# A change to a kernel

A Trainium2 kernel in Tile for eight cores. Each change is traced through the code before it is run; then its result is given, and at the end why.

## The inputs

From the reference program:

~~~python
kernel_name = 'mk_seq_postln_d1_jaxref_r8_65a276'
~~~

The reference program's inputs, by name, type and shape, before any split over the cores:

~~~text
L0_attn_hidden: bfloat16 [8, 256, 128]
L0_attn_W_in: bfloat16 [128, 1028]
L0_attn_dt_bias: bfloat16 [4]
L0_attn_A_log: bfloat16 [4]
L0_attn_norm_weight: bfloat16 [256]
L0_attn_W_out: bfloat16 [256, 128]
L0_ffn_shared_w1: bfloat16 [128, 512]
L0_ffn_shared_b1: bfloat16 [512]
L0_ffn_shared_w2: bfloat16 [512, 128]
L0_ffn_shared_b2: bfloat16 [128]
L0_ffn_router_w: bfloat16 [128, 8]
L0_ffn_router_b: bfloat16 [8]
L0_ffn_exp_w1: bfloat16 [8, 128, 512]
L0_ffn_exp_b1: bfloat16 [8, 512]
L0_ffn_exp_w2: bfloat16 [8, 512, 128]
L0_ffn_exp_b2: bfloat16 [8, 128]
~~~

## The kernel

This version passes the check below.

~~~python
import ml_dtypes
import numpy as np
from concourse import mybir
BF = mybir.dt.bfloat16
F32 = mybir.dt.float32
I32 = mybir.dt.int32
ACT = mybir.ActivationFunctionType
ALU = mybir.AluOpType
ENG = mybir.EngineType
PI = float(np.pi)
def input_shard_spec():
    return {"L0_attn_hidden": (("core_a", "core_b", "hbm"), None, None)}
def kernel(tc, ins, outs):
    nc = tc.nc
    out = outs[0]
    g = lambda n: ins[n]
    hid, W_in = g("L0_attn_hidden"), g("L0_attn_W_in")
    PE, ACTE, DVE, POOL, SP = nc.tensor, nc.scalar, nc.vector, nc.gpsimd, nc.sync
    u = np.arange(128)
    tri_np = (u[:, None] <= u[None, :]).astype(np.float32)
    mask_np = np.where(u[None, :] < u[:, None], -1e30, 0.0)
    hsel_np = (u[:, None] // 32 == np.arange(4)[None, :]).astype(np.float32)
    cb_np = np.concatenate([tri_np, np.ones((128, 128)), mask_np, hsel_np], axis=1)
    invf = (1.0 / 10000.0 ** (np.arange(32, dtype=np.float32) / 32)) / (2 * np.pi)
    cf_np = np.tile(invf, 4)[:, None].astype(np.float32).view(ml_dtypes.bfloat16)
    cb_d = nc.inline_tensor(np.concatenate([cb_np.astype(ml_dtypes.bfloat16), cf_np], axis=1), name="cb_const")
    with (
        tc.sbuf_pool(name="w", bufs=1) as wp,
        tc.sbuf_pool(name="a", bufs=1) as ap,
        tc.sbuf_pool(name="hs", bufs=4) as hsp,
        tc.psum_pool(name="ps", bufs=1) as ps,
        tc.manual_schedule(engines={ENG.Activation, ENG.DVE, ENG.PE, ENG.Pool, ENG.SP}),
    ):
        TT, TS, STT = DVE.tensor_tensor, DVE.tensor_scalar, DVE.scalar_tensor_tensor
        act, mm = ACTE.activation, PE.matmul
        def T(shape, dt, name):
            return ap.tile(shape, dt, name=name)
        def W(shape, name):
            return wp.tile(shape, BF, name=name)
        def P(shape, dt, name, tag):
            return ps.tile(shape, dt, name=name, tag=tag)
        x = W([128, 2, 128], "x")
        SP.dma_start(out=x[:], in_=hid[0].rearrange("(c p) d -> p c d", p=128))
        cb = W([128, 390], "cb")
        win = W([128, 516], "win")
        win2 = W([128, 512], "win2")
        ACTE.dma_start(out=win[:], in_=W_in[:, 512:1028])
        SP.dma_start(out=win2[:], in_=W_in[:, 0:512])
        SP.dma_start(out=cb[:], in_=cb_d[:, :])
        ACTE.preload_act_table_set("natural_log_exp_and_others")
        identb = W([128, 128], "identb")
        POOL.memset(identb[:], 1.0)
        POOL.affine_select(out=identb[:], in_=identb[:], pattern=[[-1, 128]], compare_op=ALU.is_equal, fill=0.0, base=0, channel_multiplier=1)
        dtb = W([1, 4], "dtb")
        POOL.dma_start(out=dtb[:], in_=g("L0_attn_dt_bias")[None, :])
        alog = W([128, 4], "alog")
        POOL.dma_start(out=alog[:], in_=g("L0_attn_A_log")[None, :].to_broadcast([128, 4]))
        consts = {}
        for nm, v in (("mhalf", -0.5), ("halfpi", PI / 2), ("eps6", 1e-6), ("eps5", 1e-5)):
            t = wp.tile([128, 1], F32, name=nm)
            POOL.memset(t[:], v)
            consts[nm] = t
        mhalf, halfpi, eps6, eps5 = (consts[k] for k in ("mhalf", "halfpi", "eps6", "eps5"))
        w1t = [W([128, 1, 512], "w1s"), W([128, 4, 512], "w1a"), W([128, 4, 512], "w1b")]
        wr = [W([128, 1, 512], "wrs"), W([128, 4, 512], "wra"), W([128, 4, 512], "wrb")]
        srcs = [g("L0_ffn_shared_w1")[None, :, :], g("L0_ffn_exp_w1")[0:4], g("L0_ffn_exp_w1")[4:8]]
        bsrc = [g("L0_ffn_shared_b1")[None, :], g("L0_ffn_exp_b1")[0:4], g("L0_ffn_exp_b1")[4:8]]
        w2t = [W([128, 1, 4, 128], "w2s"), W([128, 4, 4, 128], "w2a"), W([128, 4, 4, 128], "w2b")]
        w2src = [g("L0_ffn_shared_w2")[None, :, :], g("L0_ffn_exp_w2")[0:4], g("L0_ffn_exp_w2")[4:8]]
        wout = W([128, 2, 128], "wout")
        nw = W([128, 2], "nw")
        rwp = W([128, 8], "rwp")
        rwr = W([128, 8], "rwr")
        b2 = W([9, 128], "b2")
        def load_w1(k):
            n = srcs[k].shape[0]
            SP.dma_start(out=w1t[k][0:127], in_=srcs[k][:, 0:127, :].rearrange("e d f -> d e f"))
            SP.dma_start(out=wr[k][:], in_=srcs[k][:, 127, :][None, :, :].to_broadcast([128, n, 512]))
            SP.dma_start(out=w1t[k][127:128], in_=bsrc[k][None, :, :])
        load_w1(0)
        load_w1(1)
        SP.dma_start(out=wout[:], in_=g("L0_attn_W_out").rearrange("(c p) d -> p c d", p=128))
        SP.dma_start(out=nw[:], in_=g("L0_attn_norm_weight").rearrange("(c p) -> p c", p=128))
        SP.dma_start(out=rwp[0:127, :], in_=g("L0_ffn_router_w")[0:127, :])
        SP.dma_start(out=rwr[:], in_=g("L0_ffn_router_w")[127:128, :].to_broadcast([128, 8]))
        SP.dma_start(out=rwp[127:128, :], in_=g("L0_ffn_router_b")[None, :])
        SP.dma_start(out=w2t[0][:], in_=w2src[0].rearrange("e (p j) d -> p e j d", j=4))
        load_w1(2)
        for k in (1, 2):
            SP.dma_start(out=w2t[k][:], in_=w2src[k].rearrange("e (p j) d -> p e j d", j=4))
        SP.dma_start(out=b2[0:8, :], in_=g("L0_ffn_exp_b2")[:, :])
        SP.dma_start(out=b2[8:9, :], in_=g("L0_ffn_shared_b2")[None, :])
        def w1v(e):
            return w1t[0][:, 0, :] if e == 0 else w1t[1 + (e - 1) // 4][:, (e - 1) % 4, :]
        def w2v(e):
            return w2t[0][:, 0] if e == 0 else w2t[1 + (e - 1) // 4][:, (e - 1) % 4]
        def fold(e):
            k, i = (0, 0) if e == 0 else (1 + (e - 1) // 4, (e - 1) % 4)
            eng = DVE if e == 8 else POOL
            eng.tensor_tensor(out=w1t[k][0:127, i, :], in0=w1t[k][0:127, i, :], in1=wr[k][0:127, i, :], op=ALU.subtract)
        tri256, trib = cb[:, 0:256], cb[:, 0:128]
        onesb, maskb, hsel = cb[:, 128:256], cb[:, 256:384], cb[:, 384:388]
        cf = cb[:, 388:390].bitcast(F32)
        ones_row = W([1, 128], "ones_row")
        DVE.memset(ones_row[:], 1.0)
        xT = T([128, 258], BF, "xT")
        DVE.memset(xT[:, 256:258], 0.0)
        x1T = [T([128, 128], BF, f"x1T_{c}") for c in range(2)]
        for c in range(2):
            DVE.memset(x1T[c][96:128, :], 1.0)
        mvx, mx2 = [], []
        def xstats(c):
            st = T([128, 6], F32, f"stx{c}")
            DVE.bn_stats(out=st[:], in_=x[:, c, :])
            mv = T([128, 2], F32, f"mvx{c}")
            DVE.bn_aggr(out=mv[:], in_=st[:])
            m2 = T([128, 1], F32, f"mx2{c}")
            TS(out=m2[:], in0=mv[:, 0:1], scalar1=2.0, scalar2=None, op0=ALU.mult)
            mvx.append(mv)
            mx2.append(m2)
        xt_ps = P([128, 256], BF, "xt_ps", "b0")
        for c in range(2):
            PE.transpose(xt_ps[:, c * 128:(c + 1) * 128], x[:, c, :], identb[:])
        DVE.tensor_copy(out=xT[:, 0:256], in_=xt_ps[:])
        xstats(0)
        dt_ps = P([128, 2, 2, 4], F32, "dt_ps", "b1")
        for sh in range(2):
            for c in range(2):
                mm(dt_ps[:, sh, c, :], lhsT=xT[:, sh + c * 128: sh + c * 128 + 128], rhs=win[:, 512:516],
                   start=(sh == 0 and c == 0), stop=False, skip_group_check=True)
        mm(dt_ps[:], lhsT=ones_row[:], rhs=dtb[0:1, None, None, :].to_broadcast([1, 2, 2, 4]), start=False, stop=True, skip_group_check=True)
        pb = P([128, 2, 256], F32, "pb", "b3")
        pc = P([128, 2, 256], F32, "pc", "b4")
        px = P([128, 2, 256], F32, "px", "b5")
        pz = P([128, 2, 256], F32, "pz", "b6")
        for eo in range(2):
            mm(pb[:, eo, :], lhsT=win[:, eo:256:2], rhs=xT[:, 0:256], start=True, stop=True)
        for eo in range(2):
            mm(pc[:, eo, :], lhsT=win[:, 256 + eo:512:2], rhs=xT[:, 0:256], start=True, stop=True)
        for c in range(2):
            mm(pz[:, c, :], lhsT=win2[:, c * 128:(c + 1) * 128], rhs=xT[:, 0:256], start=True, stop=True)
        vm = T([128, 2, 2, 4], F32, "vm")
        TS(out=vm[:], in0=dt_ps[:], scalar1=40.0, scalar2=None, op0=ALU.min)
        ee = T([128, 2, 2, 4], F32, "ee")
        act(ee[:], vm[:], ACT.Exp)
        ll = T([128, 2, 2, 4], F32, "ll")
        act(ll[:], ee[:], ACT.Ln, bias=1.0)
        eA = T([128, 4], F32, "eA")
        act(eA[:], alog[:], ACT.Exp)
        ACTE.preload_act_table_set("silu_and_others")
        dth = T([128, 2, 4], BF, "dth")
        TT(out=dth[:], in0=dt_ps[:, 0], in1=ll[:, 0], op=ALU.max)
        dt = T([128, 2, 2, 4], F32, "dt")
        TT(out=dt[:], in0=dt_ps[:], in1=ll[:], op=ALU.max)
        dtl = T([128, 2, 4], BF, "dtl")
        TT(out=dtl[:], in0=dt[:, 0], in1=dth[:], op=ALU.subtract)
        eAb = eA[:, None, :].to_broadcast([128, 2, 4])
        dta = T([128, 2, 4], BF, "dta")
        STT(out=dta[:], in0=dt[:, 0], scalar=-1.0, in1=eAb, op0=ALU.mult, op1=ALU.mult)
        ndta = T([128, 2, 4], BF, "ndta")
        TT(out=ndta[:], in0=dt[:, 0], in1=eAb, op=ALU.mult)
        cum = [P([128, 128], F32, f"cum{c}", ["b2", "b0"][c]) for c in range(2)]
        for c in range(2):
            steps = [(t, b) for t in (dth, dtl) for b in range(c + 1)]
            for n, (t, b) in enumerate(steps):
                for h in range(4):
                    mm(cum[c][32 * h:32 * h + 32, :], lhsT=t[:, b, h:h + 1].to_broadcast([128, 32]), rhs=(trib if b == c else onesb),
                       start=(n == 0), stop=(n == len(steps) - 1), skip_group_check=True, tile_position=(0, 32 * h))
        bc = T([128, 2, 4, 128], BF, "bc")
        DVE.tensor_copy(out=bc[:, :, 0:2, :].rearrange("p c e t -> p e c t"), in_=pb[:].rearrange("p e (c t) -> p e c t", c=2))
        act(bc[:, :, 2:4, :].rearrange("p c e t -> p e c t"), pc[:].rearrange("p e (c t) -> p e c t", c=2), ACT.Copy)
        sz = T([128, 2, 256], BF, "sz")
        act(sz[:], pz[:], ACT.Silu)
        sn = [T([128, 128], BF, f"sn{c}") for c in range(2)]
        cs = [T([128, 128], BF, f"cs{c}") for c in range(2)]
        S2PI = 2 * PI * (1 - 2.0 ** -22)
        ki = [T([128, 128], I32, f"ki{c}") for c in range(2)]
        fr = [T([128, 128], F32, f"fr{c}") for c in range(2)]
        fa = [T([128, 128], F32, f"fa{c}") for c in range(2)]
        for c in range(2):
            TS(out=ki[c][:], in0=cum[c][:], scalar1=cf, scalar2=None, op0=ALU.mult)
        for c in range(2):
            STT(out=fr[c][:], in0=cum[c][:], scalar=cf, in1=ki[c][:], op0=ALU.mult, op1=ALU.subtract)
            act(sn[c][:], fr[c][:], ACT.Sin, scale=S2PI)
            STT(out=fa[c][:], in0=fr[c][:], scalar=-1.0, in1=fr[c][:], op0=ALU.mult, op1=ALU.max)
            act(cs[c][:], fa[c][:], ACT.Sin, scale=-S2PI, bias=halfpi[:, 0:1])
        ACTE.preload_act_table_set("natural_log_exp_and_others")
        for c in range(2):
            mm(px[:, c, :], lhsT=xT[:, c * 128:(c + 1) * 128], rhs=win2[:, 256:512], start=True, stop=True)
        D = T([128, 3, 4, 128], BF, "D")
        q_ps = P([128, 2, 4], F32, "q_ps", "b2")
        prod = T([128, 2, 2, 128], BF, "prod")
        def decay(k, tag):
            sb, tb = ((0, 0), (0, 1), (1, 1))[k]
            da = P([128, 4, 128], F32, f"da{k}", tag)
            steps = [(trib, ndta[:, sb, :, None].to_broadcast([128, 4, 128]))]
            if sb == tb:
                steps.append((identb[:], maskb[:, None, :].to_broadcast([128, 4, 128])))
            else:
                steps.append((onesb, dta[:, sb, :, None].to_broadcast([128, 4, 128])))
            for n, (l, r) in enumerate(steps):
                mm(da[:], lhsT=l, rhs=r, start=(n == 0), stop=False, skip_group_check=True)
            for h in range(4):
                mm(da[:, h, :], lhsT=dta[:, tb, h:h + 1].to_broadcast([128, 128]), rhs=trib, start=False, stop=(h == 3), skip_group_check=True)
            return da
        def rope_products(c):
            p1 = T([128, 4, 128], BF, f"p1_{c}")
            p2 = T([128, 4, 128], BF, f"p2_{c}")
            TT(out=p2[:], in0=bc[:, c], in1=sn[c][:, None, :].to_broadcast([128, 4, 128]), op=ALU.mult)
            TT(out=p1[:], in0=bc[:, c], in1=cs[c][:, None, :].to_broadcast([128, 4, 128]), op=ALU.mult)
            return p1, p2
        er = T([128, 2, 2, 128], BF, "er")
        orr = T([128, 2, 2, 128], BF, "orr")
        def rope_sums(c, p1, p2):
            TT(out=er[:, c], in0=p1[:, 0::2, :], in1=p2[:, 1::2, :], op=ALU.subtract)
            TT(out=orr[:, c], in0=p2[:, 0::2, :], in1=p1[:, 1::2, :], op=ALU.add)
        def qprod():
            for c in range(2):
                POOL.tensor_tensor(out=prod[:, c], in0=bc[:, c, 0:2, :], in1=bc[:, c, 2:4, :], op=ALU.mult)
            for c in range(2):
                for eo in range(2):
                    mm(q_ps[:, c, :], lhsT=prod[:, c, eo, :], rhs=hsel, start=(c == 0 and eo == 0), stop=(eo == 1), skip_group_check=True)
        whh = T([128, 2, 4], F32, "whh")
        gq = T([128, 2, 4], F32, "gq")
        xw = T([128, 2, 4, 64], BF, "xw")
        xg = T([128, 2, 4, 64], BF, "xg")
        def weigh(c, dst, wt):
            TT(out=dst[:, c], in0=px[:, c, :].rearrange("p (h q) -> p h q", h=4), in1=wt[:, c, :, None].to_broadcast([128, 4, 64]), op=ALU.mult)
        da0 = decay(0, "b7")
        fold(0)
        qprod()
        da1 = decay(1, "b0")
        POOL.tensor_tensor(out=whh[:], in0=dt[:, 0], in1=dt[:, 1], op=ALU.add)
        POOL.tensor_scalar(out=whh[:], in0=whh[:], scalar1=0.5, scalar2=None, op0=ALU.mult)
        pA = rope_products(0)
        rope_sums(0, *pA)
        STT(out=gq[:], in0=q_ps[:], scalar=-0.5, in1=dt[:, 1], op0=ALU.mult, op1=ALU.mult)
        pB = rope_products(1)
        M = T([128, 3, 4, 128], BF, "M")
        s = [P([128, 3, 128], F32, f"s{h}", ["b3", "b4", "b6", "b1"][h]) for h in range(4)]
        def scores(sb, t0, t1, col):
            for k, t in enumerate((er, orr)):
                for h in range(4):
                    rs = slice(32 * h, 32 * h + 32)
                    mm(s[h][:, col:col + t1 - t0, :], lhsT=t[rs, sb, 0, :], rhs=t[rs, t0:t1, 1, :], start=(k == 0), stop=(k == 1), skip_group_check=True, tile_position=(32 * h, 0))
        fold(1)
        scores(0, 0, 1, 0)
        weigh(0, xw, whh)
        weigh(0, xg, gq)
        act(D[:, 0], da0[:], ACT.Exp)
        act(D[:, 1], da1[:], ACT.Exp)
        yT = [P([128, 2, 128], F32, f"yT{c}", ["b7", "b5"][c]) for c in range(2)]
        def y_first(c):
            for pr in range(2):
                mm(yT[c][:, pr, :], lhsT=xg[:, c, 2 * pr:2 * pr + 2, :], rhs=identb[:], start=(pr == 0), stop=False, skip_group_check=True)
        def y_add(c, blk, sb, h, stop):
            po = slice(64 * (h % 2), 64 * (h % 2) + 64)
            mm(yT[c][po, h // 2, :], lhsT=xw[:, sb, h, :], rhs=M[:, blk, h, :], start=False, stop=stop, skip_group_check=True)
        da2 = decay(2, "b2")
        act(D[:, 2], da2[:], ACT.Exp)
        y_first(0)
        for h in range(4):
            TT(out=M[:, 0, h, :], in0=s[h][:, 0, :], in1=D[:, 0, h, :], op=ALU.mult)
        for h in range(4):
            y_add(0, 0, 0, h, True)
        nwf = wp.tile([128, 2], F32, name="nwf")
        POOL.tensor_copy(out=nwf[:], in_=nw[:])
        wo = W([128, 2, 128], "wo")
        for k in range(2):
            act(wo[:, k, :], wout[:, k, :], ACT.Copy, scale=nwf[:, k:k + 1])
        fold(2)
        MB = lambda h: TT(out=M[:, 1:3, h, :], in0=s[h][:, 1:3, :], in1=D[:, 1:3, h, :], op=ALU.mult)
        yg = [T([128, 2, 128], BF, f"yg{c}") for c in range(2)]
        sq = [T([128, 2, 128], BF, f"sq{c}") for c in range(2)]
        o_ps = [P([128, 128], F32, f"o{c}", ["b0", "b5"][c]) for c in range(2)]
        ss_ps = [P([128, 1], F32, f"ss{c}", ["b2", "b1"][c]) for c in range(2)]
        small = lambda nm: T([128, 1], F32, nm)
        r1 = [T([128, 128], F32, f"r1{c}") for c in range(2)]
        x1b = [T([128, 128], BF, f"x1b{c}") for c in range(2)]
        def gate(c):
            TT(out=yg[c][:], in0=yT[c][:], in1=sz[:, :, c * 128:(c + 1) * 128], op=ALU.mult)
        def oproj(c):
            for k in range(2):
                mm(o_ps[c][:], lhsT=yg[c][:, k, :], rhs=wo[:, k, :], start=(k == 0), stop=(k == 1))
        def sumsq(c):
            for k in range(2):
                mm(ss_ps[c][:], lhsT=sq[c][:, k, :], rhs=onesb[:, 0:1], start=(k == 0), stop=(k == 1))
        def rsqrt_act(src, scale, eps, nm):
            l, r = small("l" + nm), small("r" + nm)
            act(l[:], src, ACT.Ln, scale=scale, bias=eps[:, 0:1])
            act(r[:], l[:], ACT.Exp, scale=-0.5)
            return r
        def rsqrt_pool(src, scale, eps, nm):
            l, r = small("l" + nm), small("r" + nm)
            TS(out=l[:], in0=src, scalar1=scale, scalar2=eps, op0=ALU.mult, op1=ALU.add)
            POOL.tensor_tensor(out=r[:], in0=l[:], in1=mhalf[:], op=ALU.pow)
            return r
        def stats(src, nm):
            st, mv = T([128, 6], F32, f"st{nm}"), T([128, 2], F32, f"mv{nm}")
            DVE.bn_stats(out=st[:], in_=src)
            DVE.bn_aggr(out=mv[:], in_=st[:])
            return mv
        def norm(out_, src, mv, r):
            TS(out=out_, in0=src, scalar1=mv[:, 0:1], scalar2=r[:, 0:1], op0=ALU.subtract, op1=ALU.mult)
        def ostats(c):
            mvo = stats(o_ps[c][:], f"o{c}")
            junk = T([128, 128], BF, f"junk{c}")
            sxo = small(f"sxo{c}")
            STT(out=junk[:], in0=o_ps[c][:], scalar=2.0 / 128, in1=x[:, c, :], op0=ALU.mult, op1=ALU.mult, accum_out=sxo[:])
            nc2 = small(f"nc2{c}")
            STT(out=nc2[:], in0=mvo[:, 0:1], scalar=mx2[c][:, 0:1], in1=sxo[:], op0=ALU.mult, op1=ALU.subtract)
            return mvo, nc2
        def varsum(c, r, mvo, nc2):
            t1, var = small(f"t1{c}"), small(f"var{c}")
            STT(out=t1[:], in0=mvo[:, 1:2], scalar=r[:, 0:1], in1=nc2[:], op0=ALU.mult, op1=ALU.subtract)
            STT(out=var[:], in0=t1[:], scalar=r[:, 0:1], in1=mvx[c][:, 1:2], op0=ALU.mult, op1=ALU.add)
            return var
        def resid(c, r, mvo):
            STT(out=r1[c][:], in0=o_ps[c][:], scalar=r[:, 0:1], in1=x[:, c], op0=ALU.mult, op1=ALU.add)
            m = small(f"m1{c}")
            STT(out=m[:], in0=mvo[:, 0:1], scalar=r[:, 0:1], in1=mvx[c][:, 0:1], op0=ALU.mult, op1=ALU.add)
            return m
        fill_n = [0]
        def fill(n, tag):
            f = P([128, 512], F32, f"fill{fill_n[0]}", tag)
            fill_n[0] += 1
            for _ in range(n):
                mm(f[:], lhsT=identb[:], rhs=win2[:], start=True, stop=True)
        def tr(c, tag):
            xp = P([128, 128], BF, f"x1t{c}", tag)
            PE.transpose(xp[:], x1b[c][:], identb[:])
            DVE.tensor_copy(out=x1T[c][0:127, :], in_=xp[0:127, :])
        fill(2, "b2")
        TT(out=er[:, 1], in0=pB[0][:, 0::2, :], in1=pB[1][:, 1::2, :], op=ALU.subtract)
        gate(0)
        act(sq[0][:], yg[0][:], ACT.Square)
        TT(out=orr[:, 1], in0=pB[1][:, 0::2, :], in1=pB[0][:, 1::2, :], op=ALU.add)
        oproj(0)
        scores(0, 1, 2, 1)
        sumsq(0)
        scores(1, 1, 2, 2)
        rr = rsqrt_act(ss_ps[0][:], 1.0 / 256, eps6, "ra")
        mvo = ostats(0)
        weigh(1, xw, whh)
        var = varsum(0, rr, *mvo)
        m1 = resid(0, rr, mvo[0])
        rr = rsqrt_act(var[:], 1.0, eps5, "la")
        ACTE.preload_act_table_set("gelu_and_others")
        fill(6, "b2")
        MB(0)
        TS(out=x1b[0][:], in0=r1[0][:], scalar1=m1[:, 0:1], scalar2=rr[:, 0:1], op0=ALU.subtract, op1=ALU.mult)
        MB(1)
        tr(0, "b2")
        weigh(1, xg, gq)
        MB(2)
        MB(3)
        fold(3)
        fold(4)
        POOL.tensor_tensor(out=rwp[0:127, :], in0=rwp[0:127, :], in1=rwr[0:127, :], op=ALU.subtract)
        for e in (5, 6, 7):
            fold(e)
        acc = [T([128, 128], F32, f"acc{c}") for c in range(2)]
        every = [wp.tile([64, 8, 256], BF, name=f"every{c}") for c in range(2)]
        items = [(c, e) for c in range(2) for e in range(9)]
        hts = {}
        cbn, cbb = {}, {}
        ybank = {}
        def ffn1(i):
            c, e = items[i]
            hp = P([128, 4, 128], F32, f"h_{c}_{e}", ["b3", "b4", "b6"][i % 3])
            for j in range(4):
                mm(hp[:, j, :], lhsT=w1v(e)[:, j::4], rhs=x1T[c][:], start=True, stop=True)
            ht = hsp.tile([128, 4, 128], BF, name=f"ht_{c}_{e}", tag="ht")
            act(ht[:], hp[:], ACT.Gelu)
            hts[i] = ht
        def ffn2(i):
            c, e = items[i]
            if i == 17:
                ybank[0] = P([128, 2, 128], F32, f"y_{i}", "b5")
            elif i % 2 == 0:
                ybank[0] = P([128, 2, 128], F32, f"y_{i}", ["b7", "b2", "b1"][(i // 2) % 3])
            yp = ybank[0][:, i % 2, :]
            ht = hts.pop(i)
            for j in range(4):
                mm(yp, lhsT=ht[:, j, :], rhs=w2v(e)[:, j, :], start=(j == 0), stop=(j == 3))
            def add():
                if e == 0:
                    TT(out=acc[c][:], in0=yp, in1=x1b[c][:], op=ALU.add)
                else:
                    STT(out=acc[c][:], in0=yp, scalar=cbn[c][:, e - 1:e], in1=acc[c][:], op0=ALU.mult, op1=ALU.add)
            return add
        def router1(c):
            lg = P([128, 8], F32, f"lg{c}", "b0")
            mm(lg[:], lhsT=x1T[c][:], rhs=rwp[:], start=True, stop=True)
            mx = T([128, 8], F32, f"mx{c}")
            DVE.max(out=mx[:], in_=lg[:])
            df = T([128, 8], F32, f"df{c}")
            TS(out=df[:], in0=lg[:], scalar1=mx[:, 0:1], scalar2=None, op0=ALU.subtract)
            th = T([128, 8], F32, f"th{c}")
            act(th[:], df[:], ACT.Tanh, scale=0.5)
            return lg, mx, th
        def router2(c, lg, mx, th):
            om = T([128, 8], F32, f"om{c}")
            zz, se, dn, rc = small(f"zz{c}"), small(f"se{c}"), small(f"dn{c}"), small(f"rc{c}")
            ex = T([128, 8], F32, f"ex{c}")
            em = T([128, 8], F32, f"em{c}")
            cn = T([128, 8], F32, f"cn{c}")
            cx = T([128, 9], BF, f"cx{c}")
            cbn[c], cbb[c] = cn, cx
            POOL.memset(cx[:, 8:9], 1.0)
            TS(out=om[:], in0=th[:], scalar1=-1.0, scalar2=1.0, op0=ALU.mult, op1=ALU.add)
            yield
            DVE.reciprocal(out=om[:], in_=om[:])
            yield
            STT(out=ex[:], in0=th[:], scalar=1.0, in1=om[:], op0=ALU.add, op1=ALU.mult, accum_out=zz[:])
            yield
            STT(out=em[:], in0=lg[:], scalar=mx[:, 1:2], in1=ex[:], op0=ALU.is_ge, op1=ALU.mult, accum_out=se[:])
            yield
            STT(out=dn[:], in0=zz[:], scalar=1e-9, in1=se[:], op0=ALU.mult, op1=ALU.add)
            yield
            DVE.reciprocal(out=rc[:], in_=dn[:])
            yield
            TS(out=cn[:], in0=em[:], scalar1=rc[:, 0:1], scalar2=None, op0=ALU.mult)
            TS(out=cx[:, 0:8], in0=em[:], scalar1=rc[:, 0:1], scalar2=None, op0=ALU.mult)
            yield
        ct = [T([9, 128], BF, f"ct{c}") for c in range(2)]
        def bias2a(c):
            ctp = P([9, 128], BF, f"ctp{c}", "b0")
            PE.transpose(ctp[:], cbb[c][:], identb[:])
            DVE.tensor_copy(out=ct[c][:], in_=ctp[:])
        def bias2b(c):
            by = P([128, 128], F32, f"by{c}", "b0")
            mm(by[:], lhsT=ct[c][:], rhs=b2[:], start=True, stop=True)
            TT(out=acc[c][:], in0=by[:], in1=acc[c][:], op=ALU.add)
        mine = [T([128, 128], BF, f"mine{c}") for c in range(2)]
        def send(c):
            with tc.collective(replica_groups=[list(range(8))], shared_outs=[every[c][:]], sems=1) as col:
                (recv,) = col.sems
                col.remote_dma_broadcast_einops(every[c][:], mine[c][:], remote_sem=recv, repeat="R (a b) f -> S a R (b f)", sizes={"b": 2})
                col.wait_inc(recv, 16, acquire=[every[c][:]])
            SP.dma_start(out=out[:, c * 128:(c + 1) * 128, :].rearrange("r (a b) d -> a r (b d)", b=2), in_=every[c][:])
        adds = {}
        st = {}
        def step(i):
            if i + 2 < len(items):
                ffn1(i + 2)
            adds[i] = ffn2(i)
        ffn1(0)
        ffn1(1)
        lmt = router1(0)
        r2 = router2(0, *lmt)
        y_first(1)
        for h in range(4):
            y_add(1, 1, 0, h, False)
            y_add(1, 2, 1, h, True)
        gate(1)
        TT(out=sq[1][:], in0=yg[1][:], in1=yg[1][:], op=ALU.mult)
        step(0)
        oproj(1)
        sumsq(1)
        xstats(1)
        next(r2)
        rr = rsqrt_pool(ss_ps[1][:], 1.0 / 256, 1e-6, "rb")
        next(r2)
        mvo = ostats(1)
        next(r2)
        step(1)
        next(r2)
        next(r2)
        next(r2)
        var = varsum(1, rr, *mvo)
        next(r2)
        rr2 = rsqrt_pool(var[:], 1.0, 1e-5, "lb")
        m1 = resid(1, rr, mvo[0])
        adds[0]()
        adds[1]()
        step(2)
        TS(out=x1b[1][:], in0=r1[1][:], scalar1=m1[:, 0:1], scalar2=rr2[:, 0:1], op0=ALU.subtract, op1=ALU.mult)
        step(3)
        step(4)
        tr(1, "b5")
        fold(8)
        adds[2]()
        adds[3]()
        step(5)
        lmt = router1(1)
        r2 = router2(1, *lmt)
        adds[4]()
        next(r2)
        step(6)
        next(r2)
        adds[5]()
        next(r2)
        next(r2)
        bias2a(0)
        step(7)
        bias2b(0)
        next(r2)
        adds[6]()
        next(r2)
        adds[7]()
        next(r2)
        step(8)
        step(9)
        adds[8]()
        mv = stats(acc[0][:], "fa")
        adds[9]()
        rr = rsqrt_pool(mv[:, 1:2], 1.0, 1e-5, "fa")
        step(10)
        bias2a(1)
        step(11)
        bias2b(1)
        adds[10]()
        norm(mine[0][:], acc[0][:], mv, rr)
        send(0)
        adds[11]()
        for i in (12, 14):
            step(i)
            step(i + 1)
            adds[i]()
            adds[i + 1]()
        ACTE.preload_act_table_set("natural_log_exp_and_others")
        step(16)
        step(17)
        adds[16]()
        adds[17]()
        mv = stats(acc[1][:], "fb")
        rr = rsqrt_act(mv[:, 1:2], 1.0, eps5, "fb")
        norm(mine[1][:], acc[1][:], mv, rr)
        send(1)
~~~

## The check

Each version is built for the chip and then run in the instruction-level simulator with its race detector on. The run must end, and the outputs must be finite and agree with the reference within bounds. A version can fail by a data race, a semaphore race, a deadlock, NaN or inf, wrong values, a read of memory that it has not written, or a refusal by the build. The simulator fills memory that was never written with NaN and refuses most reads of bytes that still belong to an earlier tile. Tile gives a tile its slot at its first write; tiles of one tag take their slots in the order in which the code first writes them, while other ready work may be reordered; a deadlock over slots is found when the kernel is built. The race detector takes semaphore waits and drains, with what follows from them, as order. Queue order serves between TensorE's matmuls and transposes, except in the row-tile case below; on another engine it does not order a compute instruction's write after an earlier compute instruction's read, whatever the distance. It also counts as data races, when nothing orders them, two engines on one PSUM bank and 32-partition quadrant, reads included; two matmuls from different row tiles of one tiling mode into one bank and quadrant; and two Pool instructions in which different Q7 cores both read or both write the same 16 partitions, the cores being counted from each operand's start partition. A wait on an engine's compute instruction covers its earlier compute instructions. Most reads of SBUF or PSUM bytes last written under another tensor's name are refused, padding included.

## Change 1, to the kernel above

~~~diff
--- before.py
+++ after.py
@@ -62,42 +62,33 @@
             consts[nm] = t
         mhalf, halfpi, eps6, eps5 = (consts[k] for k in ("mhalf", "halfpi", "eps6", "eps5"))
         w1t = [W([128, 1, 512], "w1s"), W([128, 4, 512], "w1a"), W([128, 4, 512], "w1b")]
-        wr = [W([128, 1, 512], "wrs"), W([128, 4, 512], "wra"), W([128, 4, 512], "wrb")]
-        srcs = [g("L0_ffn_shared_w1")[None, :, :], g("L0_ffn_exp_w1")[0:4], g("L0_ffn_exp_w1")[4:8]]
-        bsrc = [g("L0_ffn_shared_b1")[None, :], g("L0_ffn_exp_b1")[0:4], g("L0_ffn_exp_b1")[4:8]]
         w2t = [W([128, 1, 4, 128], "w2s"), W([128, 4, 4, 128], "w2a"), W([128, 4, 4, 128], "w2b")]
+        w1src = [g("L0_ffn_shared_w1")[None, :, :], g("L0_ffn_exp_w1")[0:4], g("L0_ffn_exp_w1")[4:8]]
         w2src = [g("L0_ffn_shared_w2")[None, :, :], g("L0_ffn_exp_w2")[0:4], g("L0_ffn_exp_w2")[4:8]]
         wout = W([128, 2, 128], "wout")
         nw = W([128, 2], "nw")
-        rwp = W([128, 8], "rwp")
-        rwr = W([128, 8], "rwr")
+        rw = W([128, 8], "rw")
+        rb = W([1, 8], "rb")
         b2 = W([9, 128], "b2")
-        def load_w1(k):
-            n = srcs[k].shape[0]
-            SP.dma_start(out=w1t[k][0:127], in_=srcs[k][:, 0:127, :].rearrange("e d f -> d e f"))
-            SP.dma_start(out=wr[k][:], in_=srcs[k][:, 127, :][None, :, :].to_broadcast([128, n, 512]))
-            SP.dma_start(out=w1t[k][127:128], in_=bsrc[k][None, :, :])
-        load_w1(0)
-        load_w1(1)
+        b1 = W([128, 9, 128], "b1")
         SP.dma_start(out=wout[:], in_=g("L0_attn_W_out").rearrange("(c p) d -> p c d", p=128))
         SP.dma_start(out=nw[:], in_=g("L0_attn_norm_weight").rearrange("(c p) -> p c", p=128))
-        SP.dma_start(out=rwp[0:127, :], in_=g("L0_ffn_router_w")[0:127, :])
-        SP.dma_start(out=rwr[:], in_=g("L0_ffn_router_w")[127:128, :].to_broadcast([128, 8]))
-        SP.dma_start(out=rwp[127:128, :], in_=g("L0_ffn_router_b")[None, :])
-        SP.dma_start(out=w2t[0][:], in_=w2src[0].rearrange("e (p j) d -> p e j d", j=4))
-        load_w1(2)
-        for k in (1, 2):
-            SP.dma_start(out=w2t[k][:], in_=w2src[k].rearrange("e (p j) d -> p e j d", j=4))
+        SP.dma_start(out=w1t[1][:], in_=w1src[1].rearrange("e d f -> d e f"))
+        SP.dma_start(out=b1[0:128:32, 1:9, :], in_=g("L0_ffn_exp_b1").rearrange("e (j p) -> j e p", j=4))
+        SP.dma_start(out=b1[0:128:32, 0, :], in_=g("L0_ffn_shared_b1").rearrange("(j p) -> j p", j=4))
+        SP.dma_start(out=rw[:], in_=g("L0_ffn_router_w")[:, :])
+        SP.dma_start(out=rb[:], in_=g("L0_ffn_router_b")[None, :])
+        SP.dma_start(out=w2t[1][:], in_=w2src[1].rearrange("e (j p) d -> p e j d", j=4))
+        SP.dma_start(out=w1t[2][:], in_=w1src[2].rearrange("e d f -> d e f"))
+        SP.dma_start(out=w2t[2][:], in_=w2src[2].rearrange("e (j p) d -> p e j d", j=4))
+        SP.dma_start(out=w1t[0][:], in_=w1src[0].rearrange("e d f -> d e f"))
+        SP.dma_start(out=w2t[0][:], in_=w2src[0].rearrange("e (j p) d -> p e j d", j=4))
         SP.dma_start(out=b2[0:8, :], in_=g("L0_ffn_exp_b2")[:, :])
         SP.dma_start(out=b2[8:9, :], in_=g("L0_ffn_shared_b2")[None, :])
         def w1v(e):
             return w1t[0][:, 0, :] if e == 0 else w1t[1 + (e - 1) // 4][:, (e - 1) % 4, :]
         def w2v(e):
             return w2t[0][:, 0] if e == 0 else w2t[1 + (e - 1) // 4][:, (e - 1) % 4]
-        def fold(e):
-            k, i = (0, 0) if e == 0 else (1 + (e - 1) // 4, (e - 1) % 4)
-            eng = DVE if e == 8 else POOL
-            eng.tensor_tensor(out=w1t[k][0:127, i, :], in0=w1t[k][0:127, i, :], in1=wr[k][0:127, i, :], op=ALU.subtract)
         tri256, trib = cb[:, 0:256], cb[:, 0:128]
         onesb, maskb, hsel = cb[:, 128:256], cb[:, 256:384], cb[:, 384:388]
         cf = cb[:, 388:390].bitcast(F32)
@@ -106,8 +97,6 @@
         xT = T([128, 258], BF, "xT")
         DVE.memset(xT[:, 256:258], 0.0)
         x1T = [T([128, 128], BF, f"x1T_{c}") for c in range(2)]
-        for c in range(2):
-            DVE.memset(x1T[c][96:128, :], 1.0)
         mvx, mx2 = [], []
         def xstats(c):
             st = T([128, 6], F32, f"stx{c}")
@@ -123,6 +112,7 @@
             PE.transpose(xt_ps[:, c * 128:(c + 1) * 128], x[:, c, :], identb[:])
         DVE.tensor_copy(out=xT[:, 0:256], in_=xt_ps[:])
         xstats(0)
+        xstats(1)
         dt_ps = P([128, 2, 2, 4], F32, "dt_ps", "b1")
         for sh in range(2):
             for c in range(2):
@@ -203,17 +193,15 @@
             for h in range(4):
                 mm(da[:, h, :], lhsT=dta[:, tb, h:h + 1].to_broadcast([128, 128]), rhs=trib, start=False, stop=(h == 3), skip_group_check=True)
             return da
-        def rope_products(c):
-            p1 = T([128, 4, 128], BF, f"p1_{c}")
-            p2 = T([128, 4, 128], BF, f"p2_{c}")
-            TT(out=p2[:], in0=bc[:, c], in1=sn[c][:, None, :].to_broadcast([128, 4, 128]), op=ALU.mult)
-            TT(out=p1[:], in0=bc[:, c], in1=cs[c][:, None, :].to_broadcast([128, 4, 128]), op=ALU.mult)
-            return p1, p2
+        p1 = [T([128, 4, 128], BF, f"p1_{c}") for c in range(2)]
+        p2 = [T([128, 4, 128], BF, f"p2_{c}") for c in range(2)]
+        def rope_product(eng, c, dst, w):
+            eng.tensor_tensor(out=dst[c][:], in0=bc[:, c], in1=w[c][:, None, :].to_broadcast([128, 4, 128]), op=ALU.mult)
         er = T([128, 2, 2, 128], BF, "er")
         orr = T([128, 2, 2, 128], BF, "orr")
-        def rope_sums(c, p1, p2):
-            TT(out=er[:, c], in0=p1[:, 0::2, :], in1=p2[:, 1::2, :], op=ALU.subtract)
-            TT(out=orr[:, c], in0=p2[:, 0::2, :], in1=p1[:, 1::2, :], op=ALU.add)
+        def rope_sums(eng, c):
+            eng.tensor_tensor(out=er[:, c], in0=p1[c][:, 0::2, :], in1=p2[c][:, 1::2, :], op=ALU.subtract)
+            eng.tensor_tensor(out=orr[:, c], in0=p2[c][:, 0::2, :], in1=p1[c][:, 1::2, :], op=ALU.add)
         def qprod():
             for c in range(2):
                 POOL.tensor_tensor(out=prod[:, c], in0=bc[:, c, 0:2, :], in1=bc[:, c, 2:4, :], op=ALU.mult)
@@ -227,15 +215,19 @@
         def weigh(c, dst, wt):
             TT(out=dst[:, c], in0=px[:, c, :].rearrange("p (h q) -> p h q", h=4), in1=wt[:, c, :, None].to_broadcast([128, 4, 64]), op=ALU.mult)
         da0 = decay(0, "b7")
-        fold(0)
+        wo = W([128, 2, 128], "wo")
+        POOL.tensor_tensor(out=wo[:], in0=wout[:], in1=nw[:, :, None].to_broadcast([128, 2, 128]), op=ALU.mult)
         qprod()
         da1 = decay(1, "b0")
         POOL.tensor_tensor(out=whh[:], in0=dt[:, 0], in1=dt[:, 1], op=ALU.add)
         POOL.tensor_scalar(out=whh[:], in0=whh[:], scalar1=0.5, scalar2=None, op0=ALU.mult)
-        pA = rope_products(0)
-        rope_sums(0, *pA)
+        rope_product(DVE, 0, p2, sn)
+        rope_product(DVE, 0, p1, cs)
+        rope_product(POOL, 1, p1, cs)
+        rope_sums(DVE, 0)
         STT(out=gq[:], in0=q_ps[:], scalar=-0.5, in1=dt[:, 1], op0=ALU.mult, op1=ALU.mult)
-        pB = rope_products(1)
+        rope_product(DVE, 1, p2, sn)
+        rope_sums(POOL, 1)
         M = T([128, 3, 4, 128], BF, "M")
         s = [P([128, 3, 128], F32, f"s{h}", ["b3", "b4", "b6", "b1"][h]) for h in range(4)]
         def scores(sb, t0, t1, col):
@@ -243,7 +235,6 @@
                 for h in range(4):
                     rs = slice(32 * h, 32 * h + 32)
                     mm(s[h][:, col:col + t1 - t0, :], lhsT=t[rs, sb, 0, :], rhs=t[rs, t0:t1, 1, :], start=(k == 0), stop=(k == 1), skip_group_check=True, tile_position=(32 * h, 0))
-        fold(1)
         scores(0, 0, 1, 0)
         weigh(0, xw, whh)
         weigh(0, xg, gq)
@@ -263,12 +254,6 @@
             TT(out=M[:, 0, h, :], in0=s[h][:, 0, :], in1=D[:, 0, h, :], op=ALU.mult)
         for h in range(4):
             y_add(0, 0, 0, h, True)
-        nwf = wp.tile([128, 2], F32, name="nwf")
-        POOL.tensor_copy(out=nwf[:], in_=nw[:])
-        wo = W([128, 2, 128], "wo")
-        for k in range(2):
-            act(wo[:, k, :], wout[:, k, :], ACT.Copy, scale=nwf[:, k:k + 1])
-        fold(2)
         MB = lambda h: TT(out=M[:, 1:3, h, :], in0=s[h][:, 1:3, :], in1=D[:, 1:3, h, :], op=ALU.mult)
         yg = [T([128, 2, 128], BF, f"yg{c}") for c in range(2)]
         sq = [T([128, 2, 128], BF, f"sq{c}") for c in range(2)]
@@ -329,39 +314,37 @@
         def tr(c, tag):
             xp = P([128, 128], BF, f"x1t{c}", tag)
             PE.transpose(xp[:], x1b[c][:], identb[:])
-            DVE.tensor_copy(out=x1T[c][0:127, :], in_=xp[0:127, :])
+            DVE.tensor_copy(out=x1T[c][:], in_=xp[:])
         fill(2, "b2")
-        TT(out=er[:, 1], in0=pB[0][:, 0::2, :], in1=pB[1][:, 1::2, :], op=ALU.subtract)
+        for h in range(4):
+            act(xw[:, 1, h, :], px[:, 1, 64 * h:64 * h + 64], ACT.Copy, scale=whh[:, 1, h:h + 1])
+        scores(0, 1, 2, 1)
+        scores(1, 1, 2, 2)
         gate(0)
         act(sq[0][:], yg[0][:], ACT.Square)
-        TT(out=orr[:, 1], in0=pB[1][:, 0::2, :], in1=pB[0][:, 1::2, :], op=ALU.add)
         oproj(0)
-        scores(0, 1, 2, 1)
         sumsq(0)
-        scores(1, 1, 2, 2)
+        MB(0)
         rr = rsqrt_act(ss_ps[0][:], 1.0 / 256, eps6, "ra")
         mvo = ostats(0)
-        weigh(1, xw, whh)
         var = varsum(0, rr, *mvo)
         m1 = resid(0, rr, mvo[0])
         rr = rsqrt_act(var[:], 1.0, eps5, "la")
         ACTE.preload_act_table_set("gelu_and_others")
         fill(6, "b2")
-        MB(0)
+        MB(1)
+        MB(2)
         TS(out=x1b[0][:], in0=r1[0][:], scalar1=m1[:, 0:1], scalar2=rr[:, 0:1], op0=ALU.subtract, op1=ALU.mult)
-        MB(1)
+        weigh(1, xg, gq)
         tr(0, "b2")
-        weigh(1, xg, gq)
-        MB(2)
         MB(3)
-        fold(3)
-        fold(4)
-        POOL.tensor_tensor(out=rwp[0:127, :], in0=rwp[0:127, :], in1=rwr[0:127, :], op=ALU.subtract)
-        for e in (5, 6, 7):
-            fold(e)
+        y_first(1)
+        for h in range(4):
+            y_add(1, 1, 0, h, False)
+            y_add(1, 2, 1, h, True)
         acc = [T([128, 128], F32, f"acc{c}") for c in range(2)]
         every = [wp.tile([64, 8, 256], BF, name=f"every{c}") for c in range(2)]
-        items = [(c, e) for c in range(2) for e in range(9)]
+        items = [(c, e) for c in range(2) for e in (1, 2, 3, 4, 5, 6, 7, 8, 0)]
         hts = {}
         cbn, cbb = {}, {}
         ybank = {}
@@ -369,7 +352,9 @@
             c, e = items[i]
             hp = P([128, 4, 128], F32, f"h_{c}_{e}", ["b3", "b4", "b6"][i % 3])
             for j in range(4):
-                mm(hp[:, j, :], lhsT=w1v(e)[:, j::4], rhs=x1T[c][:], start=True, stop=True)
+                mm(hp[:, j, :], lhsT=b1[32 * j:32 * j + 1, e, :], rhs=onesb[32 * j:32 * j + 1, :], start=(j == 0), stop=False, skip_group_check=True, tile_position=(32 * j, 0))
+            for j in range(4):
+                mm(hp[:, j, :], lhsT=w1v(e)[:, j * 128:(j + 1) * 128], rhs=x1T[c][:], start=False, stop=True, skip_group_check=True)
             ht = hsp.tile([128, 4, 128], BF, name=f"ht_{c}_{e}", tag="ht")
             act(ht[:], hp[:], ACT.Gelu)
             hts[i] = ht
@@ -381,17 +366,23 @@
                 ybank[0] = P([128, 2, 128], F32, f"y_{i}", ["b7", "b2", "b1"][(i // 2) % 3])
             yp = ybank[0][:, i % 2, :]
             ht = hts.pop(i)
+            if e == 0:
+                mm(yp, lhsT=ct[c][:], rhs=b2[:], start=True, stop=False, skip_group_check=True)
+                mm(yp, lhsT=identb[:], rhs=x1b[c][:], start=False, stop=False, skip_group_check=True)
             for j in range(4):
-                mm(yp, lhsT=ht[:, j, :], rhs=w2v(e)[:, j, :], start=(j == 0), stop=(j == 3))
+                mm(yp, lhsT=ht[:, j, :], rhs=w2v(e)[:, j, :], start=(j == 0 and e > 0), stop=(j == 3), skip_group_check=True)
             def add():
                 if e == 0:
-                    TT(out=acc[c][:], in0=yp, in1=x1b[c][:], op=ALU.add)
+                    TT(out=acc[c][:], in0=yp, in1=acc[c][:], op=ALU.add)
+                elif e == 1:
+                    TS(out=acc[c][:], in0=yp, scalar1=cbn[c][:, 0:1], scalar2=None, op0=ALU.mult)
                 else:
                     STT(out=acc[c][:], in0=yp, scalar=cbn[c][:, e - 1:e], in1=acc[c][:], op0=ALU.mult, op1=ALU.add)
             return add
         def router1(c):
             lg = P([128, 8], F32, f"lg{c}", "b0")
-            mm(lg[:], lhsT=x1T[c][:], rhs=rwp[:], start=True, stop=True)
+            mm(lg[:], lhsT=ones_row[:], rhs=rb[:], start=True, stop=False)
+            mm(lg[:], lhsT=x1T[c][:], rhs=rw[:], start=False, stop=True)
             mx = T([128, 8], F32, f"mx{c}")
             DVE.max(out=mx[:], in_=lg[:])
             df = T([128, 8], F32, f"df{c}")
@@ -428,10 +419,6 @@
             ctp = P([9, 128], BF, f"ctp{c}", "b0")
             PE.transpose(ctp[:], cbb[c][:], identb[:])
             DVE.tensor_copy(out=ct[c][:], in_=ctp[:])
-        def bias2b(c):
-            by = P([128, 128], F32, f"by{c}", "b0")
-            mm(by[:], lhsT=ct[c][:], rhs=b2[:], start=True, stop=True)
-            TT(out=acc[c][:], in0=by[:], in1=acc[c][:], op=ALU.add)
         mine = [T([128, 128], BF, f"mine{c}") for c in range(2)]
         def send(c):
             with tc.collective(replica_groups=[list(range(8))], shared_outs=[every[c][:]], sems=1) as col:
@@ -449,52 +436,45 @@
         ffn1(1)
         lmt = router1(0)
         r2 = router2(0, *lmt)
-        y_first(1)
-        for h in range(4):
-            y_add(1, 1, 0, h, False)
-            y_add(1, 2, 1, h, True)
         gate(1)
         TT(out=sq[1][:], in0=yg[1][:], in1=yg[1][:], op=ALU.mult)
+        oproj(1)
         step(0)
-        oproj(1)
         sumsq(1)
-        xstats(1)
-        next(r2)
         rr = rsqrt_pool(ss_ps[1][:], 1.0 / 256, 1e-6, "rb")
         next(r2)
         mvo = ostats(1)
         next(r2)
         step(1)
-        next(r2)
-        next(r2)
         next(r2)
         var = varsum(1, rr, *mvo)
         next(r2)
         rr2 = rsqrt_pool(var[:], 1.0, 1e-5, "lb")
         m1 = resid(1, rr, mvo[0])
+        next(r2)
+        next(r2)
+        next(r2)
         adds[0]()
-        adds[1]()
         step(2)
         TS(out=x1b[1][:], in0=r1[1][:], scalar1=m1[:, 0:1], scalar2=rr2[:, 0:1], op0=ALU.subtract, op1=ALU.mult)
+        adds[1]()
         step(3)
         step(4)
         tr(1, "b5")
-        fold(8)
         adds[2]()
         adds[3]()
         step(5)
+        bias2a(0)
         lmt = router1(1)
         r2 = router2(1, *lmt)
         adds[4]()
         next(r2)
+        adds[5]()
+        next(r2)
+        next(r2)
         step(6)
         next(r2)
-        adds[5]()
-        next(r2)
-        next(r2)
-        bias2a(0)
         step(7)
-        bias2b(0)
         next(r2)
         adds[6]()
         next(r2)
@@ -506,13 +486,12 @@
         mv = stats(acc[0][:], "fa")
         adds[9]()
         rr = rsqrt_pool(mv[:, 1:2], 1.0, 1e-5, "fa")
+        POOL.tensor_scalar(out=mine[0][:], in0=acc[0][:], scalar1=mv[:, 0:1], scalar2=rr[:, 0:1], op0=ALU.subtract, op1=ALU.mult)
+        send(0)
         step(10)
+        step(11)
         bias2a(1)
-        step(11)
-        bias2b(1)
         adds[10]()
-        norm(mine[0][:], acc[0][:], mv, rr)
-        send(0)
         adds[11]()
         for i in (12, 14):
             step(i)
~~~

### Trace

1. The diff, hunk by hunk.
 - Weights: `wr`, `rwr`, `load_w1` and `fold` go. `rw`, `rb` [1,8] and `b1` [128,9,128] arrive. `w1t` and `w2t` now load in (j p) order.
 - The `x1T` memset to 1.0 goes, and `xstats(1)` moves up.
 - `p1`/`p2` become lists, and chunk 1 of the rope work is split between DVE and POOL.
 - `wo` is now one POOL product; `nwf` and its ACT copies go.
 - `tr` copies 128 partitions. `xw[:,1]` is written by ACT from `px` (b5). `scores`, `MB` and `y_first(1)` move.
 - `items` puts expert 0 last.
 - `ffn1` opens each `hp` bank (b3/b4/b6) with four K=1 bias matmuls.
 - `ffn2` adds two matmuls for e == 0, and `add` starts `acc` at e == 1.
 - `router1` adds a bias matmul. `bias2b` goes, `norm(mine[0][:], acc[0][:], mv, rr)` gives way to a `POOL.tensor_scalar`, and the `next(r2)`, `oproj(1)` and `send(0)` positions change.

2. Loads: are all bytes that are read written first? `b1[0:128:32, 1:9, :]` writes partitions 0, 32, 64, 96 for e = 1..8, and the next DMA writes e = 0 there. The reader `b1[32*j:32*j+1, e, :]` touches exactly those four rows. The destination steps partitions in dim 0, which is where the Trainium skill says a DMA takes its partition from. `w1t`, `rw` and `rb` are filled whole. `w1v(e)[:, j*128:(j+1)*128]` agrees with `(j p)` in `w2t`: for j = 3, columns 384..511 on both sides.

3. `x1T` without the memset: `tr` now writes `x1T[c][:]`, all 128 partitions by 128 columns, from a transpose that fills the whole of `xp`. The shift by the last row is gone from weights, router and `x1T` together, so the algebra is consistent.

4. Pool work: `wo`, `rope_product(POOL, 1, p1, cs)` and `rope_sums(POOL, 1)` have SBUF operands only, and every operand starts at partition 0. Each Q7 core therefore works on its own 16 partitions. `rope_sums(POOL,1)` reads `p2[1]` from DVE, and that is a cross-engine dependency which gets a semaphore. No PSUM operand reaches POOL: `mine[0]` is made from `acc[0]`, `mv` and `rr`, all in SBUF.

5. ACT's `xw[:, 1, h, :]` reads `px[:, 1, 64h:64h+64]` in b5, and DVE's `weigh(1, xg, gq)` reads the same bank. Could the two meet? Accesses by two engines to one bank within one tensor are serialised by dependency tracking. `yT1` (b5) is first written in `y_first(1)`, which follows both reads in code order and needs `xg[:,1]` anyway.

6. Slots and queue order. b3, b4 and b6 pass from `s0..s2` to `hp` after `MB(0..2)`, which precede `ffn1(0)`. b0 runs `o0`, `lg0`, `ctp0`, `lg1`, `ctp1`: `lg0` is last read at the fourth `next(r2)`, before `bias2a(0)`; `lg1` is released before `bias2a(1)`. b1 goes `s3`, `ss1`, `y_4`, with `ss1` read by `rsqrt_pool` before `step(4)`. b5 goes `yT1`, `o1`, `x1t1`, `y_17`. Is any first write placed ahead of the previous tile's last reader? None of these is, so no cycle shows.

7. Router generator: seven yields. First pass: one after `rr`, one after `mvo`, one after `step(1)`, one after `varsum`, then three, making seven before `adds[0]()`. Second pass: 1, 2 and 3, one after `step(6)`, one after `step(7)`, one after `adds[6]`, one after `adds[7]`, again seven. So `cn` is ready for `adds[0]`, and `cn[1]` for `adds[9]`.

8. `ffn2` for e == 0: i = 8 uses half 0 of its bank, and the first matmul's start clears the bits of the whole bank. i = 9 takes half 1 afterwards, with a start of its own, when half 0 is complete. i = 17 has its own tile. `ct[0]` is written by `bias2a(0)` after `step(5)`, ahead of `step(8)`. These matmuls have K = 9 and K = 128, both at row 0, and carry no explicit `tile_position`. `add` at e == 1 writes `acc` whole before later terms read it, and the residual enters through `identb` times `x1b`.

9. `ffn1` bias matmuls, run by hand for i = 0: c = 0, e = 1, `hp` in b3, 4*128*4 = 2048 bytes, one whole bank.
 - j = 0: `b1[0:1]` with `onesb[0:1]`, `tile_position=(0, 0)`, writes columns 0..127, start=True.
 - j = 1: partition 32, `tile_position=(32, 0)`, writes columns 128..255, start=False.
 - j = 2 and j = 3: `(64, 0)` and `(96, 0)`, columns 256..383 and 384..511.
 Each output spans 128 partitions, hence all four quadrants. Four consecutive TensorE instructions thus come from four row tiles of one tiling mode and write one bank and the same quadrants.

10. Does anything order them? They have disjoint columns and disjoint inputs, and both come from one engine, which gives queue order only. Disjoint columns do not help: the Trainium skill (PSUM) reports that TensorE writes from different row tiles of one tiling mode into one bank and quadrant raise the collision error at 4 or more columns per matmul, and that software must synchronise them. The check excepts row tiles from queue order. Between j = 0 and j = 1 there is no wait on a completion and no other instruction.

11. Is the pattern the same as in `scores`? No: there row tile h writes its own `s[h]`, in b3, b4, b6 and b1, so two row tiles never share a bank. In `cum` the four tiles are column tiles at (0, 32h), each in its own quadrant. Here the row tiles share `hp`. The middle trip i = 9 (b3) and the last i = 17 (b6) repeat it.

12. Weighing. The remaining places close: b5 by dependency tracking, the generator by its count, the slots by code order. The four row-tiled bias matmuls into one bank occur in the very first `ffn1(0)`, on every schedule, before any output exists. The operands look legal to the builder, with start partitions 0/32/64/96 matching the tile positions, so a refusal is less likely. The forecast is a PSUM bank conflict reported as a data race.

Verdict before the run: it fails with a data race (chance of passing: 6 in 100).

### Result

The version failed with a data race.

~~~text
concourse.bass_interp.WorkerRaceCondition: Worker process crashed during simulation: 1 (exit code 1), 2 (exit code 1), 3 (exit code 1), 4 (exit code 1), 5 (exit code 1), 6 (exit code 1), 7 (exit code 1), 8 (exit code 1)
Worker 1 raised bass_rust.PsumBankConflict: PSUM bank conflict (core 0): PE WRITE(h_0_1_452) and the earlier PE WRITE(h_0_1_452) both use PSUM bank 2, partitions 0-31, and nothing orders them: the earlier instruction is PE instruction #230 and engine PE is only synchronized with PE instructions through #208. PSUM collision: two Tensor Engine matmuls from different row tiles (stationary operands at SBUF partitions 0 and 32, tiling mode 32x128) write the same PSUM bank quadrant (partitions 0-127 and 0-127) without ordering. The PE array runs different row tiles of one tiling mode concurrently; o [cut]
Prior Instruction I-453 :  PE Matmult out=[dt.float32@h_0_1_452_set:[[512, 128], [1, 128]]] in=[dt.bfloat16@cb_110_set+128:[[390, 1], [1, 128]], dt.bfloat16@b1_143_set+128:[[1152, 1], [1, 128]]] start_tensor_calc=True stop_tensor_calc=False tile_size=(32, 128) tile_position=(0, 0) ldweights=False  layer=timed_kernel
Current Instruction I-454 :  PE Matmult out=[dt.float32@h_0_1_452_set+128:[[512, 128], [1, 128]]] in=[dt.bfloat16@cb_110_set+12608:[[390, 1], [1, 128]], dt.bfloat16@b1_143_set+36992:[[1152, 1], [1, 128]]] start_tensor_calc=False stop_tensor_calc=False tile_size=(32, 128) tile_position=(32, 0) ldweights=False  layer=timed_kernel
Prior Instruction Traceback:
File "kernel.py", line 435, in kernel
ffn1(0)
File "kernel.py", line 355, in ffn1
mm(hp[:, j, :], lhsT=b1[32 * j:32 * j + 1, e, :], rhs=onesb[32 * j:32 * j + 1, :], start=(j == 0), stop=False, skip_group_check=True, tile_position=(32 * j, 0))
~~~

## Trying a fix

Steps 9 and 10 found this fault: I-453 and I-454 are j = 0 and j = 1 of `ffn1(0)`, row tiles 0 and 32 into `h_0_1_452`, bank 2. One K=4 matmul against a broadcast identity block supplies all four bias columns from a single row tile.

~~~diff
--- before.py
+++ after.py
@@ -71,10 +71,10 @@
         rb = W([1, 8], "rb")
         b2 = W([9, 128], "b2")
-        b1 = W([128, 9, 128], "b1")
+        b1 = W([4, 9, 128], "b1")
         SP.dma_start(out=wout[:], in_=g("L0_attn_W_out").rearrange("(c p) d -> p c d", p=128))
         SP.dma_start(out=nw[:], in_=g("L0_attn_norm_weight").rearrange("(c p) -> p c", p=128))
         SP.dma_start(out=w1t[1][:], in_=w1src[1].rearrange("e d f -> d e f"))
-        SP.dma_start(out=b1[0:128:32, 1:9, :], in_=g("L0_ffn_exp_b1").rearrange("e (j p) -> j e p", j=4))
-        SP.dma_start(out=b1[0:128:32, 0, :], in_=g("L0_ffn_shared_b1").rearrange("(j p) -> j p", j=4))
+        SP.dma_start(out=b1[:, 1:9, :], in_=g("L0_ffn_exp_b1").rearrange("e (j p) -> j e p", j=4))
+        SP.dma_start(out=b1[:, 0, :], in_=g("L0_ffn_shared_b1").rearrange("(j p) -> j p", j=4))
         SP.dma_start(out=rw[:], in_=g("L0_ffn_router_w")[:, :])
         SP.dma_start(out=rb[:], in_=g("L0_ffn_router_b")[None, :])
@@ -352,6 +352,5 @@
             c, e = items[i]
             hp = P([128, 4, 128], F32, f"h_{c}_{e}", ["b3", "b4", "b6"][i % 3])
-            for j in range(4):
-                mm(hp[:, j, :], lhsT=b1[32 * j:32 * j + 1, e, :], rhs=onesb[32 * j:32 * j + 1, :], start=(j == 0), stop=False, skip_group_check=True, tile_position=(32 * j, 0))
+            mm(hp[:], lhsT=b1[:, e, :], rhs=identb[0:4, 0:4, None].to_broadcast([4, 4, 128]), start=True, stop=False, skip_group_check=True)
             for j in range(4):
                 mm(hp[:, j, :], lhsT=w1v(e)[:, j * 128:(j + 1) * 128], rhs=x1T[c][:], start=False, stop=True, skip_group_check=True)
~~~

Row k of the identity block passes only `b1[k, e, :]` into column block k, so all 512 columns receive their bias and their written bits in one instruction. The four K=128 matmuls then accumulate in queue order, as K=1 and K=128 already do in `dt_ps`. `b1` takes no more bytes per partition. The new risks are the broadcast slice and a later fault that this first trip hid; the slots and generator counts recount cleanly. Chance of passing: 85 in 100.

The patched version passed the check.

The run confirms that one full-bank matmul per `ffn1` closes the collision, and that the rest of change 1 passes with it; the patched version was not run on a chip. The fault is cured, since no two row tiles of one tiling mode write `hp` any more, and no order is added. The patch gives up the four K=1 matmuls in separate row tiles, with any overlap between them. The code shows no other place to mend.

## Why change 1 failed

The deciding rule is that queue order does not serve between different row tiles of one tiling mode that write one PSUM bank and quadrant, and that disjoint columns do not change this. It comes from the check and the PSUM page of the Trainium skill.

Before the change each bias lay in row 127 of `w1t`, against the ones in `x1T`. Each `hp` was written only by K=128 matmuls from one row position, where queue order serves.

On a chip. The change would do harm: the same page reports error 1004 at four or more columns per matmul, and these have 128.

The trace in hindsight. Step 10 decided it, on the banks and tiles set out in step 9; step 11 rightly separates `scores` and `cum`. The recounts in steps 7, 9 and 11 hold: seven yields in each pass, 2048 bytes, `hp` for i = 9 in b3 and i = 17 in b6.

A slip in step 1 is harmless: it says "`w1t` and `w2t` now load in (j p) order". Only `w2t` and `b1` do. `w1t` is still loaded by `"e d f -> d e f"`, and its order changes in the slice `w1v(e)[:, j * 128:(j + 1) * 128]`, which step 2 has right.

The first result shows that the build accepted the operands and found no deadlock over slots, but the run stopped in `ffn1(0)`. The patched version then ran to the end with values within bounds, which bears out steps 3 to 8 for the lines that the patch left alone.

To carry over. When matmuls of one tiling mode sit in different row tiles, check that no two of them write one PSUM bank and quadrant, unless a wait that covers the earlier one's completion or an explicit drain stands between them; disjoint columns and TensorE queue order do not separate them.
